# A change to a kernel

A Trainium2 kernel in raw Bass. Each change is traced through the code before it is run; then its result is given, and at the end why.

## The inputs

From the reference program:

~~~python
kernel_name = 'mk_perceiver_d2_seqx_r8_8bb12e'
~~~

The reference program's inputs, by name, type and shape:

~~~text
x: float32 [2, 128, 256]
ctx_512: float32 [2, 2048, 64]
L0_xattn_Wq: float32 [256, 256]
L0_xattn_Wkv_expand: float32 [512, 64]
L0_xattn_Wout: float32 [256, 256]
L0_attn_W_qkvz: float32 [12288, 256]
L0_attn_W_ba: float32 [64, 256]
L0_attn_conv_w: float32 [8192, 4]
L0_attn_dt_bias: float32 [32]
L0_attn_A_log: float32 [32]
L0_attn_norm_w: float32 [128]
L0_attn_W_out: float32 [256, 4096]
L0_ffn_w1: float32 [1024, 256]
L0_ffn_w2: float32 [256, 1024]
L1_xattn_Wq: float32 [2048, 256]
L1_xattn_w_kc_q: float32 [16, 128, 192]
L1_xattn_w_kc_kv: float32 [16, 128, 64]
L1_xattn_W_qr: float32 [16, 192, 64]
L1_xattn_W_kr: float32 [16, 64, 64]
L1_xattn_Wo: float32 [256, 2048]
L1_attn_W_kv_down: float32 [256, 64]
L1_attn_W_k_nope: float32 [64, 512]
L1_attn_W_k_rope: float32 [64, 256]
L1_attn_W_v: float32 [64, 512]
L1_attn_W_q_down: float32 [256, 192]
L1_attn_W_q_nope: float32 [192, 2048]
L1_attn_W_q_rope: float32 [192, 1024]
L1_attn_W_o: float32 [2048, 256]
L1_ffn_Wg: float32 [8, 256]
L1_ffn_W1: float32 [896, 256]
L1_ffn_W2: float32 [256, 896]
L1_ffn_W3: float32 [896, 256]
L1_ffn_A1: float32 [8, 32, 256]
L1_ffn_B1: float32 [8, 896, 32]
L1_ffn_A2: float32 [8, 32, 896]
L1_ffn_B2: float32 [8, 256, 32]
L1_ffn_A3: float32 [8, 32, 256]
L1_ffn_B3: float32 [8, 896, 32]
~~~

## The kernel

This version passes the check below. Parts that the changes do not touch are left out, as marked.

~~~python
from contextlib import ExitStack
import concourse.bass as bass
from concourse import mybir
F32 = mybir.dt.float32
BF16 = mybir.dt.bfloat16
U32 = mybir.dt.uint32
ALU = mybir.AluOpType
ACT = mybir.ActivationFunctionType
AX = mybir.AxisListType.X
P = 128
B = 2
D = 256
DC = D // P
TOK = B * P
CTX = 2048
LAT = 64
# ... lines 17 to 25 left out
X_H, X_K, X_CQ, X_R = 16, 128, 192, 64
XQ = X_CQ // 2
KT = CTX // P
# ... lines 29 to 47 left out
        self.eng, self.sem, self.n, self.at, self.per = eng, sem, 0, None, 0
# ... lines 49 to 52 left out
    def enter(self, i, first, per):
        self.at, self.per, self.start = i, per, self.n
        self.n -= first * per
        self.shift = first * per
    def leave(self, turns):
        used = self.n + self.shift - self.start
        assert used == self.per, used
        self.n, self.at = self.start + self.per * turns, None
def build(nc, a, upto=6):
    ctx = ExitStack()
    def sem(name):
        return ctx.enter_context(nc.semaphore(name))
    def sb(name, shape, dt=F32):
        return ctx.enter_context(nc.sbuf_tensor(name, shape, dt))
    with ctx:
        bk = [ctx.enter_context(nc.psum_tensor(f"bank{i}", [P, 512], F32))[:] for i in range(4)]
        scores = ctx.enter_context(nc.psum_tensor("scores", [P, 4, 512], F32))
        bk += [scores[:, i, :] for i in range(4)]
        X = sb("X", [P, B, D])
        cst = sb("cst", [P, C_ALL])
        xn = sb("xn", [P, B, D])
        xnT = sb("xnT", [P, DC, TOK])
# ... lines 75 to 80 left out
        ident = cst[:, C_ID:C_ID + P]
        env = dict(locals())
        s = dict(
            x_in=sem("x_in"), cst_in=sem("cst_in"), ones_set=sem("ones_set"),
            ln_var=sem("ln_var"), ln_rstd=sem("ln_rstd"), ln_xn=sem("ln_xn"),
# ... lines 86 to 100 left out
            nc.vector.tensor_scalar(veps[:], mv[:, :, 1], 1e-5, None, ALU.add).then_inc(s["ln_var"], 1)
# ... lines 102 to 107 left out
            nc.gpsimd.tensor_tensor(rstd[:], veps[:], mhalf[:, 0:B], ALU.pow).then_inc(s["ln_rstd"], 1)
# ... lines 109 to 118 left out
        env.update(ln_vector=ln_vector, ln_gpsimd=ln_gpsimd, ln_tensor=ln_tensor, ln_scalar=ln_scalar, turned=turned)
        kept, bc = ctx.enter_context(ExitStack()), ctx.enter_context(ExitStack())
        def sb_kept(name, shape, dt=F32):
            return kept.enter_context(nc.sbuf_tensor(name, shape, dt))
        def sb_bc(name, shape, dt=F32):
            return bc.enter_context(nc.sbuf_tensor(name, shape, dt))
        env["w_d"] = early_d(a, sb_kept, sb_bc, sem, nc, env["pool_link"])
# ... lines 126 to 140 left out
            def _(sp):
                sp.dma_start(X[:], a["x"].rearrange("b t d -> t b d")).then_inc(s["x_in"], 16)
                sp.dma_start(cst[:, 0:C_LV], a["cst"][:, 0:C_LV]).then_inc(s["cst_in"], 16)
                sp.wait_ge(s["x_in"], 16)
                sp.wait_ge(s["cst_in"], 16)
            @block.vector
            def _(dve):
                dve.memset(ones[:], 1.0)
                dve.memset(mhalf[:], -0.5)
# ... lines 150 to 161 left out
                    def _(dve):
                        for used in env["used"]:
                            dve.sem_clear(used)
        with nc.Block() as block:
            @block.sync
            def _(sp):
                sp.dma_start(a["out"].rearrange("b t d -> t b d"), X[:]).then_inc(s["out_done"], 16)
                sp.wait_ge(s["out_done"], 16)
def stage_a(nc, a, env, own):
    X, xnT, bk, ident, cst, s = (env[k] for k in ("X", "xnT", "bk", "ident", "cst", "s"))
    link = env["dve_link"]
    def sb(name, shape, dt=F32):
        return own.enter_context(nc.sbuf_tensor("a_" + name, shape, dt))
    def sem(name):
        env["used"].append(own.enter_context(nc.semaphore("a_" + name)))
        return env["used"][-1]
# ... lines 178 to 180 left out
    wkv = sb("wkv", [LAT, 2 * D])
    wo = sb("wo", [P, DC, D])
# ... lines 183 to 187 left out
    S = sb("S", [P, B, 4, 4, P])
    nmax = sb("nmax", [P, B, 4, 4])
    sums = sb("sums", [P, B, 4, 4])
    rec = sb("rec", [P, B, 4, 4])
    PT = sb("PT", [P, B, 4, 4, P])
# ... lines 193 to 195 left out
    sc_mm, sc_masked, nmax_done, exp_done, tr_mm, tr_cp = (sem(n) for n in "sc_mm sc_masked nmax_done exp_done tr_mm tr_cp".split())
    rec_done, pv_mm, o_cp, ot_mm, ot_cp, y_mm = (sem(n) for n in "rec_done pv_mm o_cp ot_mm ot_cp y_mm".split())
    with nc.Block() as block:
        @block.sync
        def _(sp):
            for t, d in ((ctxT, "a_ctxT"), (wq, "a_wq"), (wkv, "a_wkv"), (wo, "a_wo")):
                sp.dma_start(t[:], a[d]).then_inc(loads, 16)
            env["prefetch"](sp, "a")
        @block.gpsimd
        def _(pool):
            pool.memset(wq_pad[:], 0.0).then_inc(padded, 1)
            pool.memset(wk_pad[:], 0.0).then_inc(padded, 1)
            env["ln_gpsimd"](0)
            pool.wait_ge(padded, 2)
            pool.wait_ge(loads, 64)
            pool.tensor_copy(wk_pad[:, :, 0:A_HD], wkv[:, 0:D].rearrange("p (h e) -> p h e", h=A_H)).then_inc(padded, 1)
            for c in range(DC):
                pool.tensor_copy(wq_pad[:, c, :, 0:A_HD],
                                 wq[:, c, :].rearrange("p (h e) -> p h e", h=A_H)).then_inc(padded, 1)
# ... lines 215 to 317 left out
        wo=[sb(f"b_wo{x}", [P, RATIO, D]) for x in range(2)], wba=sb("b_wba", [P, DC, 2 * G_V]),
        dtb=sb("b_dtb", [P, G_V]), alog=sb("b_alog", [P, G_V]), normw=sb("b_normw", [P, 1]),
        w_in=sem("b_w_in"), small_in=sem("b_small_in"), slab_in=[sem(f"b_slab_in{x}") for x in range(2)],
# ... lines 321 to 332 left out
def stage_b(nc, a, env, own):
    X, xnT, bk, ident, cst, s, mhalf, ones = (env[k] for k in ("X", "xnT", "bk", "ident", "cst", "s", "mhalf", "ones"))
    vlink, plink, alink = env["dve_link"], env["pool_link"], env["act_link"]
# ... lines 336 to 340 left out
    def sb(name, shape, dt=F32):
        return own.enter_context(nc.sbuf_tensor("b_" + name, shape, dt))
    def two(name, shape):
        return [sb(f"{name}{x}", shape) for x in range(2)]
    def sem(name):
        env["used"].append(own.enter_context(nc.semaphore("b_" + name)))
        return env["used"][-1]
    w = env["w_b"]
    slab, wz, wo, wba, dtb, alog, normw = w["slab"], w["wz"], w["wo"], w["wba"], w["dtb"], w["alog"], w["normw"]
    w_in, small_in, slab_in, wz_in, wo_in = w["w_in"], w["small_in"], w["slab_in"], w["wz_in"], w["wo_in"]
# ... lines 351 to 364 left out
    r2, vi = sb("r2", [P, 2, B]), sb("vi", [P, 2, B])
# ... lines 366 to 388 left out
    with nc.Block() as block:
# ... lines 390 to 437 left out
            def body(i, more):
                if more:
                    for x in range(2):
                        pool.wait_ge(y_mm, 12 * i + 2 * LAST - 1 + x)
                        pool.tensor_tensor(T[x][:], I4[:], I4[:], ALU.mult).then_inc(t_reset, 1)
                    norm(i + 1)
                else:
                    env["w_d"]["rotate_latents"]()
                for x in range(2):
                    pool.wait_ge(h_var, 2 * i + x + 1)
                    pool.tensor_tensor(hr[x][:], hv[x][:], mhalf[:, 0:4], ALU.pow).then_inc(h_pow, 1)
# ... lines 449 to 466 left out
            def project(i, x, chunks=range(4)):
                if 0 in chunks:
                    pe.wait_ge(slab_in[x], 16 * i + 16)
                    if x or not isinstance(i, int) or i > 0:
                        pe.wait_ge(pads_cp, 2 * i + x)
                for ch in chunks:
                    for c in range(DC):
                        last = pe.matmul(PJ[ch // 2][:, ch % 2 * TOK:(ch % 2 + 1) * TOK],
                                         slab[x][:, (c * 4 + ch) * P:(c * 4 + ch + 1) * P], xnT[:, c, :],
                                         start=(c == 0), stop=(c == DC - 1))
                if 3 in chunks:
                    last.then_inc(proj_mm, 1)
# ... lines 479 to 738 left out
        def _(dve):
# ... lines 740 to 795 left out
            def keys(i):
# ... lines 797 to 828 left out
            def body(i, more):
# ... lines 830 to 884 left out
def stage_c(nc, a, env, own):
    X, bk, cst, s, xn, mhalf, ones = (env[k] for k in ("X", "bk", "cst", "s", "xn", "mhalf", "ones"))
    link, alink, plink = env["dve_link"], env["act_link"], env["pool_link"]
    FC = C_IN // P
    def sb(name, shape, dt=F32):
        return own.enter_context(nc.sbuf_tensor("c_" + name, shape, dt))
    def sem(name):
        env["used"].append(own.enter_context(nc.semaphore("c_" + name)))
        return env["used"][-1]
    w, w_in = env["w_c"]["w"], env["w_c"]["w_in"]
# ... lines 895 to 903 left out
    xq_done, tr_mm, tr_cp, h_mm, h_done, f_done, y_mm, idb = (sem(n) for n in "xq_done tr_mm tr_cp h_mm h_done f_done y_mm idb".split())
    TOT = [bk[1][:, 0:1], bk[7][:, 0:1]]
    with nc.Block() as block:
        @block.gpsimd
        def _(pool):
            env["ln_gpsimd"](2)
            pool.wait_ge(ss_done, 1)
            pool.tensor_tensor(rn[:, 0, :], ssg[:, 0, :], mhalf[:, 0:B], ALU.pow).then_inc(rn_done, 1)
            for b in range(B):
                pool.wait_ge(ss_done, b + 2)
                pool.tensor_tensor(rn[:, 1, b:b + 1], ssg[:, 1, b:b + 1], mhalf[:, 0:1], ALU.pow).then_inc(rn_done, 1)
        @block.scalar
        def _(act):
# ... lines 917 to 936 left out
        def _(pe):
# ... lines 938 to 956 left out
            for n in range(2):
# ... lines 958 to 961 left out
                last.then_inc(tr_mm, 1)
# ... lines 963 to 968 left out
            last.then_inc(y_mm, 1)
        @block.vector
        def _(dve):
            dve.tensor_copy(identb[:], cst[:, C_ID:C_ID + P]).then_inc(idb, 1)
            env["ln_vector"](2)
            def quantise(k, src, n, first, end, turn):
# ... lines 975 to 977 left out
                dve.wait_ge(rn_done, turn)
                for b in range(first, end):
                    link(dve.tensor_scalar(xs[:, b, 0:n], src[:, b, :], rn[:, k, b:b + 1], float(n) ** 0.5, ALU.mult, ALU.mult))
                link(dve.tensor_reduce(am[:, k, bs], xs[:, bs, 0:n], AX, ALU.max, apply_absolute_value=True))
                link(dve.tensor_scalar(am[:, k, bs], am[:, k, bs], 1e-5, None, ALU.max))
                link(dve.reciprocal(sc[:, k, bs], am[:, k, bs]))
                link(dve.tensor_scalar(sc[:, k, bs], sc[:, k, bs], 127.0, None, ALU.mult))
                for b in range(first, end):
                    link(dve.tensor_scalar(xr[:, b, 0:n], xs[:, b, 0:n], sc[:, k, b:b + 1], ROUND, ALU.mult, ALU.add))
                    link(dve.tensor_scalar(xr[:, b, 0:n], xr[:, b, 0:n], -ROUND, 127.0, ALU.add, ALU.min))
                    dve.tensor_scalar(xq[:, b, 0:n], xr[:, b, 0:n], -128.0, None, ALU.max).then_inc(xq_done, 1)
            def product_scale(k):
                dve.tensor_scalar(f[:, k, :], am[:, k, :], wmean[:, k:k + 1], 1.0 / 127.0, ALU.mult, ALU.mult).then_inc(f_done, 1)
            def quantise_weights(k):
                dve.wait_ge(tot_mm, k + 1)
                link(dve.tensor_scalar(wmean[:, k:k + 1], TOT[k], 1.0 / (C_IN * D), 1e-5, ALU.mult, ALU.max))
                link(dve.reciprocal(wscale[:, k:k + 1], wmean[:, k:k + 1]))
                link(dve.tensor_scalar(wr[k][:], w[k][:], wscale[:, k:k + 1], ROUND, ALU.mult, ALU.add))
                link(dve.tensor_scalar(wr[k][:], wr[k][:], -ROUND, 1.0, ALU.add, ALU.min))
                dve.tensor_scalar(wq[k][:], wr[k][:], -1.0, None, ALU.max).then_inc(wq_done, 1)
            quantise_weights(0)
            quantise(0, xn, D, 0, B, 1)
            product_scale(0)
            quantise_weights(1)
            for b in range(B):
                quantise(1, H, C_IN, b, b + 1, b + 2)
            product_scale(1)
            dve.wait_ge(f_done, 2)
            dve.wait_ge(y_mm, 1)
            for b in range(B):
# ... lines 1008 to 1358 stand in the diff
        wkvd=sb("e_wkvd", [P, DC, LAT]), wqd=sb("e_wqd", [P, DC, E_QR]),
        wkn=sb("e_wkn", [LAT, E_KV * E_NOPE]), wv=sb("e_wv", [LAT, E_KV * E_V]),
        wkr=sb("e_wkr", [LAT, E_KV, 2, 2, E_ROPE]),
        wqn=sb("e_wqn", [QH, 2, E_H * E_NOPE]),
        wqr=sb("e_wqr", [QH, 2, 2, E_H, E_ROPE]),
        wo=sb("e_wo", [P, E_H, D]), w_in=sem("e_w_in"), loads=5 + 2 * 3 + 2 * 3 + 1)
    def load(sp):
        for t, d in ((w["wkvd"], "e_wkvd"), (w["wqd"], "e_wqd"), (w["wkn"], "e_wkn"), (w["wv"], "e_wv"), (w["wqn"], "e_wqn")):
            sp.dma_start(t[:], a[d]).then_inc(w["w_in"], 16)
        kr = a["e_wkr"].rearrange("l (n e) -> l n e", n=E_KV)
        for twice in range(2):
            sp.dma_start(w["wkr"][:, :, 0, twice, :], kr).then_inc(w["w_in"], 16)
            for half in range(2):
                sp.dma_start(w["wkr"][:, :, 1, twice, half * RH:(half + 1) * RH], kr[:, :, (1 - half) * RH:(2 - half) * RH]).then_inc(w["w_in"], 16)
        for c in range(2):
            qr = a["e_wqr"][:, c, :].rearrange("p (h e) -> p h e", h=E_H)
            sp.dma_start(w["wqr"][:, c, 0], qr).then_inc(w["w_in"], 16)
            for half in range(2):
                sp.dma_start(w["wqr"][:, c, 1, :, half * RH:(half + 1) * RH], qr[:, :, (1 - half) * RH:(2 - half) * RH]).then_inc(w["w_in"], 16)
        sp.dma_start(w["wo"][:], a["e_wo"]).then_inc(w["w_in"], 16)
    w["load"] = load
    return w
def stage_e(nc, a, env, own):
    X, xnT, bk, ident, cst, s = (env[k] for k in ("X", "xnT", "bk", "ident", "cst", "s"))
    link = env["dve_link"]
    QH, RH = E_QR // 2, E_ROPE // 2
    NP = E_REP // 2
    def sb(name, shape, dt=F32):
        return own.enter_context(nc.sbuf_tensor("e_" + name, shape, dt))
    def two(name, shape):
        return [sb(f"{name}{x}", shape) for x in range(2)]
    def sem(name):
        env["used"].append(own.enter_context(nc.semaphore("e_" + name)))
        return env["used"][-1]
    w = env["w_e"]
    wkvd, wqd, wkn, wv, wkr, wqn, wqr, wo, w_in = w["wkvd"], w["wqd"], w["wkn"], w["wv"], w["wkr"], w["wqn"], w["wqr"], w["wo"], w["w_in"]
# ... lines 1395 to 1399 left out
    r1, r2 = sb("r1", [P, TOK]), sb("r2", [P, TOK])
    S, PT, oT = (two(n, [P, E_REP, P]) for n in ("S", "PT", "oT"))
    nmax, sums, rec = (two(n, [P, E_REP]) for n in ("nmax", "sums", "rec"))
    (kz, c_mm, c_cp, v_mm, v_cp, kn_mm, kr_mm, qn_mm, qr_mm, kn_cp, kr_cp, qn_cp, qr_cp, sc_mm, masked, nmax_done, exp_done,
     rec_done, norm_done, tr_mm, tr_cp, pv_mm, pv_cp, y_mm, x_acc) = (sem(n) for n in (
# ... lines 1405 to 1407 left out
    scale = (E_NOPE + E_ROPE) ** -0.5
    with nc.Block() as block:
        @block.sync
        def _(sp):
            env["prefetch"](sp, "e")
        @block.gpsimd
        def _(pool):
            env["ln_gpsimd"](4)
            for x in range(2):
                for hh in range(2):
                    pool.memset(krT[hh][x][:], 0.0).then_inc(kz, 1)
        @block.tensor
        def _(pe):
# ... lines 1421 to 1433 left out
            def project(n):
# ... lines 1435 to 1463 left out
            for n in range(E_KV):
# ... lines 1465 to 1470 left out
                for b in range(B):
                    if n:
                        pe.wait_ge(pv_cp, B * (n - 1) + b + 1)
                    tok = slice(b * P, (b + 1) * P)
# ... lines 1475 to 1498 left out
        def _(act):
# ... lines 1500 to 1516 left out
            for n in range(E_KV):
                for b in range(B):
                    act.wait_ge(nmax_done, B * n + b + 1)
                    for j in range(E_REP):
                        last = act.activation(S[b][:, j, :], S[b][:, j, :], ACT.Exp, bias=nmax[b][:, j:j + 1],
                                              accum_out=sums[b][:, j:j + 1])
# ... lines 1523 to 1531 left out
        def _(dve):
# ... lines 1533 to 1596 left out
def stage_f(nc, a, env, own):
    X, xnT, bk, ident, cst, s = (env[k] for k in ("X", "xnT", "bk", "ident", "cst", "s"))
    link = env["dve_link"]
# ... lines 1600 to 1602 left out
    def sb(name, shape, dt=F32):
        return own.enter_context(nc.sbuf_tensor("f_" + name, shape, dt))
    def sem(name):
        env["used"].append(own.enter_context(nc.semaphore("f_" + name)))
        return env["used"][-1]
    w = env["w_f"]
    wg, w1, w3, a1, a3, b1, b3, w2, a2, b2, w_in = w["wg"], w["w1"], w["w3"], w["a1"], w["a3"], w["b1"], w["b3"], w["w2"], w["a2"], w["b2"], w["w_in"]
    nm, sums, rs = sb("nm", [P, B]), sb("sums", [P, B]), sb("rs", [P, B])
# ... lines 1611 to 1621 left out
     rw_done, rw_mm, rw_cp, x2_done, x2s_done, a2_mm, a2_done, ams_done, y_mm) = (sem(n) for n in (
         "lg_mm nm_done ex_done mk_done mt_mm mt_cp a_mm am_done base_mm base_cp x1_mm x3_mm h1_done h3_done g_done gated "
         "rw_done rw_mm rw_cp x2_done x2s_done a2_mm a2_done ams_done y_mm").split())
# ... lines 1625 to 1629 left out
        def _(pool):
            env["ln_gpsimd"](5)
# ... lines 1632 to 1784 left out
    for half in range(2):
# ... lines 1786 to 1859 left out
~~~

## The check

Each version is built for the chip and then run in the instruction-level simulator with its race detector on. The run must end, and the outputs must be finite and agree with the reference within bounds. A version can fail by a data race, a semaphore race, a deadlock, NaN or inf, wrong values, a read of memory that it has not written, or a refusal by the build. The simulator fills memory that was never written with NaN and refuses most reads of bytes that still belong to an earlier tile.

## Change 1, to the kernel above

~~~diff
--- before.py
+++ after.py
@@ -1008,351 +1008,355 @@
                 link(dve.scalar_tensor_tensor(X[:, b, :], bk[6][:, b * D:(b + 1) * D], f[:, 1, b:b + 1], X[:, b, :], ALU.mult, ALU.add))
 def early_d(a, sb, sb_bc, sem, nc, link):
     w = dict(
-        KV=sb("d_KV", [P, KT, B, 2, LAT]), w128=[sb(f"d_w128{x}", [P, DC * X_K + X_CQ]) for x in range(2)],
-        w64=[sb(f"d_w64{x}", [X_R, X_CQ + LAT]) for x in range(2)], raw=sb_bc("d_raw", [P, KT, B, LAT]),
+        KV=sb("d_KV", [P, KT, B * LAT + 2]), w128=[sb(f"d_w128{x}", [P, DC * X_K + X_CQ]) for x in range(4)],
+        w64=[sb(f"d_w64{x}", [X_R, X_CQ + LAT]) for x in range(4)], raw=sb_bc("d_raw", [P, KT, B, LAT]),
         swapped=sb_bc("d_swapped", [P, KT, B, LAT]), rope=sb_bc("d_rope", [P, 2, KT, LAT]),
-        raw_in=sem("d_raw_in"), rope_in=sem("d_rope_in"), kv_done=sem("d_kv_done"), w_in=[sem(f"d_w_in{x}") for x in range(2)])
+        raw_in=sem("d_raw_in"), rope_in=sem("d_rope_in"), kv_one=sem("d_kv_one"), kv_done=sem("d_kv_done"),
+        w_in=[sem(f"d_w_in{x}") for x in range(4)])
     def load(sp):
         sp.dma_start(w["raw"][:], a["d_ctx"]).then_inc(w["raw_in"], 16)
         sp.dma_start(w["rope"][:], a["rope"]).then_inc(w["rope_in"], 16)
-        for x in range(2):
+        for x in range(4):
             sp.dma_start(w["w128"][x][:], a["d_w128"][x]).then_inc(w["w_in"][x], 16)
             sp.dma_start(w["w64"][x][:], a["d_w64"][x]).then_inc(w["w_in"][x], 16)
     def rotate_latents():
         HL = LAT // 2
         cos, sin = (w["rope"][:, k].unsqueeze(2).to_broadcast([P, KT, B, LAT]) for k in range(2))
+        for at in (0, B * LAT + 1):
+            nc.gpsimd.memset(w["KV"][:, :, at:at + 1], 1.0).then_inc(w["kv_one"], 1)
         nc.gpsimd.wait_ge(w["raw_in"], 16)
         nc.gpsimd.wait_ge(w["rope_in"], 16)
         nc.gpsimd.tensor_tensor(w["swapped"][:, :, :, 0:HL], w["raw"][:, :, :, HL:LAT], sin[:, :, :, 0:HL], ALU.mult)
         link(nc.gpsimd.tensor_tensor(w["swapped"][:, :, :, HL:LAT], w["raw"][:, :, :, 0:HL], sin[:, :, :, HL:LAT], ALU.mult))
         link(nc.gpsimd.tensor_tensor(w["raw"][:], w["raw"][:], cos, ALU.mult))
-        twice = [w[name][:].rearrange("p t b d -> p (t b) d").unsqueeze(2).to_broadcast([P, KT * B, 2, LAT]) for name in ("raw", "swapped")]
-        nc.gpsimd.tensor_tensor(w["KV"][:].rearrange("p t b h d -> p (t b) h d"), *twice, ALU.add).then_inc(w["kv_done"], 1)
+        nc.gpsimd.wait_ge(w["kv_one"], 2)
+        nc.gpsimd.tensor_tensor(w["KV"][:, :, 1:1 + B * LAT].rearrange("p t (b d) -> p t b d", b=B), w["raw"][:], w["swapped"][:], ALU.add).then_inc(w["kv_done"], 1)
     w.update(load=load, rotate_latents=rotate_latents)
     return w
 def stage_d(nc, a, env, own):
     X, xnT, bk, ident, cst, s, scores = (env[k] for k in ("X", "xnT", "bk", "ident", "cst", "s", "scores"))
-    link, alink = env["dve_link"], env["act_link"]
-    HP = X_H // 2
-    KG = KT // 4
+    link = env["dve_link"]
+    G = X_H // 2
+    STEPS = G * B * 4
+    AHEAD = 10
+    ROWS = LAT + 1
     def sb(name, shape, dt=F32):
         return own.enter_context(nc.sbuf_tensor("d_" + name, shape, dt))
-    def two(name, shape, dt=F32):
-        return [sb(f"{name}{x}", shape, dt) for x in range(2)]
+    def several(name, n, shape):
+        return [sb(f"{name}{x}", shape) for x in range(n)]
     def sem(name):
         env["used"].append(own.enter_context(nc.semaphore("d_" + name)))
         return env["used"][-1]
     KV, w128, w64, w_in = env["w_d"]["KV"], env["w_d"]["w128"], env["w_d"]["w64"], env["w_d"]["w_in"]
-    KHM = two("KHM", [P, CTX], BF16)
-    KLH = two("KLH", [P, CTX], BF16)
-    kh, km, kr = two("kh", [P, 512], BF16), two("km", [P, 512], BF16), two("kr", [P, 512])
-    qh, wc = sb("qh", [P, TOK]), sb("wc", [XQ, 2, P])
-    r1, r2, qr = sb("r1", [XQ, 2, TOK]), sb("r2", [XQ, 2, TOK]), sb("qr", [XQ, 2, TOK])
-    QHH, QMM, QHL = two("QHH", [P, TOK], BF16), two("QMM", [P, TOK], BF16), two("QHL", [P, TOK], BF16)
-    qres = sb("qres", [P, TOK])
-    Pr = two("Pr", [P, CTX])
-    Pt = [sb(f"Pt{g}", [P, 4, P]) for g in range(KG)]
-    nm2, negm, sums, rc = sb("nm2", [P, B, 2]), sb("negm", [P, B]), sb("sums", [P, B]), sb("rc", [P, B])
+    KM = sb("KM", [P, CTX])
+    KA = several("KA", B, [ROWS, CTX])
+    QA, QM = several("QA", 3, [ROWS, B, TOK]), several("QM", 3, [P, TOK])
+    qh, wc = several("qh", 2, [P, TOK]), several("wc", 2, [XQ, 2, LAT])
+    r1, r2, qr = (several(n, 2, [XQ, 2, TOK]) for n in ("r1", "r2", "qr"))
+    PT = several("PT", 2, [P, 4, TOK])
+    nm, negm = sb("nm", [P, 2, B, 2, 4]), sb("negm", [P, 2, B * 2])
+    rec = sb("rec", [P, B, 2])
     ctxc = sb("ctxc", [P, B, X_H * LAT])
     wkv, wo = sb("wkv", [X_K, X_H, LAT]), sb("wo", [P, X_H, D])
-    ccT, wlo = two("ccT", [P, TOK]), sb("wlo", [P, HP, D])
-    tail_in = sem("tail_in")
-    (kvt_mm, kh_done, kr_done, k_high, km_done, k_done, qh_done, f1_mm, f1_cp, f2_mm, rope_done, f3_mm, q_done, sc_mm, max_done, exp_done, rc_done, tr_mm,
-     tr_act, tr_dve, pv_mm, ev_done) = (sem(n) for n in (
-         "kvt_mm kh_done kr_done k_high km_done k_done qh_done f1_mm f1_cp f2_mm rope_done f3_mm q_done sc_mm max_done exp_done rc_done tr_mm "
-         "tr_act tr_dve pv_mm ev_done").split())
-    KB = [bk[0], bk[1], bk[2]]
-    TP, CT, FB = [bk[0], bk[1]], bk[2], bk[3]
-    def pairs(eng, body):
-        body(0, True, False)
-        with eng.Fori(1, HP - 1) as p:
-            body(p, False, False)
-        body(HP - 1, False, True)
+    ccT, wlo = sb("ccT", [P, G, TOK]), sb("wlo", [P, G, D])
+    (tail_in, ka_in, ones_set, kt_mm, kt_cp, f1_mm, f1_cp, f2_mm, rope_mul, rope_done, f3_mm, q_done, mx_mm, mx_done,
+     negm_done, row_mm, row_cp, st_mm, exp_done, pv_mm, rec_done, ev_done, w_mm, w_cp, ct_mm, ct_cp, y_mm) = (sem(n) for n in (
+         "tail_in ka_in ones_set kt_mm kt_cp f1_mm f1_cp f2_mm rope_mul rope_done f3_mm q_done mx_mm mx_done "
+         "negm_done row_mm row_cp st_mm exp_done pv_mm rec_done ev_done w_mm w_cp ct_mm ct_cp y_mm").split())
+    MX, PV, FB = [bk[0], bk[1]], bk[2], bk[3]
+    KB = [bk[4], bk[5], bk[6], bk[0]]
+    ST = [scores[:, 0:2, :].rearrange("p g k -> p (g k)"), scores[:, 2:4, :].rearrange("p g k -> p (g k)")]
+    Y = [bk[4], bk[5]]
+    def front_bank(h):
+        return PV if h in (1, 3) else FB
+    def front_at(n):
+        g, k = n // 8 + 2, n % 8
+        return (2 * g + k // 3, k % 3) if g < G and k < 6 else None
+    def fold_at(n):
+        return {47 + k: k for k in range(7)}.get(n, 7 if n == 55 else None)
+    def turn_at(n):
+        return n - 56 if 56 <= n < 63 else None
     with nc.Block() as block:
         @block.sync
         def _(sp):
+            sp.wait_ge(kt_cp, 4)
+            for b in range(B):
+                sp.dma_start(KA[b][0:LAT, :], KM[b * LAT:(b + 1) * LAT, :]).then_inc(ka_in, 16)
+            def next_weights(h):
+                sp.wait_ge(f2_mm, h - 3)
+                sp.dma_start(w128[h % 4][:], a["d_w128"][h]).then_inc(w_in[h % 4], 16)
+                sp.dma_start(w64[h % 4][:], a["d_w64"][h]).then_inc(w_in[h % 4], 16)
+            for h in range(4, 8):
+                next_weights(h)
             sp.dma_start(wo[:], a["d_wo"]).then_inc(tail_in, 16)
             sp.dma_start(wkv[:], a["d_wkv"]).then_inc(tail_in, 16)
             env["prefetch"](sp, "d")
-            with sp.Fori(0, HP - 1) as p:
-                for x in range(2):
-                    sp.wait_ge(f2_mm, 2 * p + x + 1)
-                    sp.dma_start(w128[x][:], a["d_w128"][bass.ds(2 * p + 2 + x, 1)].rearrange("h p n -> (h p) n")).then_inc(w_in[x], 16)
-                    sp.dma_start(w64[x][:], a["d_w64"][bass.ds(2 * p + 2 + x, 1)].rearrange("h p n -> (h p) n")).then_inc(w_in[x], 16)
+            for h in range(8, X_H):
+                next_weights(h)
         @block.gpsimd
         def _(pool):
             env["ln_gpsimd"](3)
+            pool.wait_ge(s["ln_rstd"], 4)
+            for b in range(B):
+                pool.memset(KA[b][LAT:ROWS, :], 1.0).then_inc(ones_set, 1)
+            pool.wait_ge(ones_set, B)
+            for h in range(X_H):
+                x = h % 2
+                pool.wait_ge(rope_mul, h + 1)
+                if h >= 2:
+                    pool.wait_ge(f3_mm, h - 1)
+                pool.tensor_tensor(qr[x][:], r1[x][:], r2[x][:], ALU.add).then_inc(rope_done, 1)
         @block.tensor
         def _(pe):
-            def turn_keys(k):
-                if k >= 3:
-                    pe.wait_ge(kr_done, k - 2)
-                    pe.wait_ge(kh_done, k - 2)
+            pe.wait_ge(env["w_d"]["kv_done"], 1)
+            for k in range(4):
                 for j in range(4):
-                    last = pe.transpose(KB[k % 3][:, j * P:(j + 1) * P],
-                                        KV[:, 4 * (k % 4) + j, k // 4].rearrange("p h d -> p (h d)"), ident)
-                last.then_inc(kvt_mm, 1)
-            pe.wait_ge(env["w_d"]["kv_done"], 1)
-            for k in range(3):
-                turn_keys(k)
+                    last = pe.transpose(KB[k][:, j * P:(j + 1) * P], KV[:, 4 * k + j, 1:1 + B * LAT], ident)
+                last.then_inc(kt_mm, 1)
             env["ln_tensor"](3)
             pe.wait_ge(s["ln_xT"], env["turned"](3))
-            def front1(p, x):
-                h = 2 * p + x
-                pe.wait_ge(w_in[x], 32 * p + 32)
-                pe.wait_ge(q_done, h)
+            def front1(h):
+                x, bank = h % 4, front_bank(h)
+                pe.wait_ge(w_in[x], 32 * (h // 4) + 32)
+                if h >= 4:
+                    pe.wait_ge(q_done, h)
+                elif h >= 2:
+                    pe.wait_ge(q_done, h - 1)
                 for c in range(DC):
-                    pe.matmul(FB[:, 0:TOK], w128[x][:, c * X_K:(c + 1) * X_K], xnT[:, c, :], start=(c == 0), stop=(c == DC - 1))
+                    pe.matmul(bank[:, 0:TOK], w128[x][:, c * X_K:(c + 1) * X_K], xnT[:, c, :], start=(c == 0), stop=(c == DC - 1))
                 for half in range(2):
-                    last = pe.matmul(FB[0:XQ, TOK + half * P:TOK + (half + 1) * P].rearrange("p (b d) -> p b d", b=B),
-                                     w64[x][:, half * XQ:(half + 1) * XQ],
-                                     w64[x][:, X_CQ:].unsqueeze(1).to_broadcast([X_R, B, LAT]), start=True, stop=True)
+                    last = pe.matmul(bank[0:XQ, TOK + half * LAT:TOK + (half + 1) * LAT], w64[x][:, half * XQ:(half + 1) * XQ],
+                                     w64[x][:, X_CQ:], start=True, stop=True)
                 last.then_inc(f1_mm, 1)
-            def front2(p, x):
-                pe.wait_ge(f1_cp, 2 * p + x + 1)
+            def front2(h):
+                x, bank = h % 4, front_bank(h)
+                pe.wait_ge(f1_cp, h + 1)
                 for half in range(2):
-                    last = pe.matmul(FB[0:XQ, half * TOK:(half + 1) * TOK], w128[x][:, DC * X_K + half * XQ:DC * X_K + (half + 1) * XQ],
-                                     qh[:], start=True, stop=True)
+                    last = pe.matmul(bank[0:XQ, half * TOK:(half + 1) * TOK], w128[x][:, DC * X_K + half * XQ:DC * X_K + (half + 1) * XQ],
+                                     qh[h % 2][:], start=True, stop=True)
                 last.then_inc(f2_mm, 1)
-            def front3(p, x):
-                pe.wait_ge(rope_done, 2 * p + x + 1)
+            def front3(h):
+                x, bank = h % 2, front_bank(h)
+                pe.wait_ge(rope_done, h + 1)
                 for half in range(2):
-                    last = pe.matmul(FB[:, 0:TOK], wc[:, half, :], qr[:, half, :], start=(half == 0), stop=(half == 1))
+                    pe.matmul(bank[0:LAT, 0:TOK], wc[x][:, half, :], qr[x][:, half, :], start=(half == 0), stop=(half == 1))
+                for half in range(2):
+                    last = pe.matmul(bank[LAT:P, 0:P], wc[x][:, half, :], qr[x][:, half, P:TOK], start=(half == 0), stop=(half == 1))
                 last.then_inc(f3_mm, 1)
-            def turn(m, b, g):
-                if g >= 2:
-                    pe.wait_ge(tr_act, 2 * m + g - 1)
-                elif not (isinstance(m, int) and m == 0):
-                    pe.wait_ge(tr_dve, 2 * m + g - 1)
+            def front(h, part):
+                (front1, front2, front3)[part](h)
+            def maxima(m):
+                g, hh, c = m // 8, m % 8 // 4, m % 4
+                keys, q = slice(c * 512, (c + 1) * 512), slice(hh * P, (hh + 1) * P)
+                pe.wait_ge(q_done, 2 * g + hh + 1)
+                if m:
+                    pe.wait_ge(mx_done, 2 * m - 1)
+                pe.matmul(MX[0], QA[g % 3][0:LAT, 0, q], KM[0:LAT, keys], start=True, stop=True).then_inc(mx_mm, 1)
+                if m:
+                    pe.wait_ge(mx_done, 2 * m)
+                pe.matmul(MX[1], QM[g % 3][LAT:P, q], KM[LAT:P, keys], start=True, stop=True).then_inc(mx_mm, 1)
+            def rows(g):
+                pe.wait_ge(negm_done, g + 1)
+                pe.wait_ge(q_done, min(2 * g + 4, X_H))
+                if g == G - 1:
+                    pe.wait_ge(w_cp, 7)
+                for k in range(2 * B):
+                    last = pe.matmul(FB[LAT:ROWS, k * P:(k + 1) * P], negm[:, g % 2, k:k + 1], ident, start=True, stop=True)
+                last.then_inc(row_mm, 1)
+            def score(n):
+                g, b, t = n // 8, n // 4 % 2, n % 4
+                if n == 0:
+                    pe.wait_ge(ka_in, 16 * B)
+                    pe.wait_ge(ones_set, B)
+                if n % 8 == 0:
+                    pe.wait_ge(row_cp, g + 1)
+                if n >= 2:
+                    pe.wait_ge(exp_done, n - 1)
                 for j in range(4):
-                    at = (4 * g + j) * P
-                    last = pe.transpose(TP[g % 2][:, j * P:(j + 1) * P], Pr[b][:, at:at + P], ident)
-                last.then_inc(tr_mm, 1)
-            def weigh(m, b):
-                pe.wait_ge(ev_done, m)
-                for g in range(KG):
-                    pe.wait_ge(tr_act if g < 2 else tr_dve, 2 * m + g % 2 + 1)
-                    for j in range(4):
-                        t = 4 * g + j
-                        last = pe.matmul(CT[:, 0:LAT], Pt[g][:, j, :], KV[:, t, b, 0, :], start=(t == 0), stop=(t == KT - 1))
-                last.then_inc(pv_mm, 1)
-            front1(0, 0)
-            turn_keys(3)
-            front2(0, 0)
-            turn_keys(4)
-            front3(0, 0)
-            turn_keys(5)
-            def body(p, first, last_pair):
-                for x in range(2):
-                    for b in range(B):
-                        n = 4 * p + 2 * x + b
-                        nxt = (p, 1) if x == 0 else (p + 1, 0)
-                        more = not (last_pair and x == 1)
-                        pe.wait_ge(q_done, 2 * p + x + 1)
-                        pe.wait_ge(exp_done, n)
-                        before = not (first and x == 0 and b == 0)
-                        if first and x == 0 and b == 1:
-                            pe.wait_ge(kr_done, 2 * KG)
-                        if before:
-                            turn(n - 1, 1 - b, 0)
-                            turn(n - 1, 1 - b, 1)
-                        if first and x == 0:
-                            pe.wait_ge(k_done, KG * (b + 1))
-                        tok = slice(b * P, (b + 1) * P)
-                        for g in range(KG):
-                            keys = slice(g * 512, (g + 1) * 512)
-                            pe.matmul(scores[:, g, :], QHH[x][:, tok], KHM[b][:, keys], start=True, stop=False)
-                            pe.matmul(scores[:, g, :], QMM[x][:, tok], KHM[b][:, keys], start=False, stop=False)
-                            pe.matmul(scores[:, g, :], QHL[x][:, tok], KLH[b][:, keys], start=False, stop=True).then_inc(sc_mm, 1)
-                        if first and x == 0 and b == 0:
-                            turn_keys(6)
-                            turn_keys(7)
-                        if before:
-                            turn(n - 1, 1 - b, 2)
-                            turn(n - 1, 1 - b, 3)
-                        if more and b == 0:
-                            front1(*nxt)
-                        if more and b == 1:
-                            front3(*nxt)
-                        if before:
-                            weigh(n - 1, 1 - b)
-                        if more and b == 0:
-                            front2(*nxt)
-            pairs(pe, body)
-            pe.wait_ge(exp_done, 4 * HP)
-            for g in range(KG):
-                turn(4 * HP - 1, 1, g)
-            weigh(4 * HP - 1, 1)
+                    key = (4 * t + j) * P
+                    last = pe.matmul(ST[n % 2][:, j * TOK:(j + 1) * TOK], KA[b][:, key:key + P], QA[g % 3][:, b, :], start=True, stop=True)
+                last.then_inc(st_mm, 1)
+            def weigh(n):
+                g, b, t = n // 8, n // 4 % 2, n % 4
+                pe.wait_ge(exp_done, n + 1)
+                if t == 0 and n:
+                    pe.wait_ge(ev_done, n // 4)
+                for j in range(4):
+                    for hh in range(2):
+                        last = pe.matmul(PV[:, hh * ROWS:(hh + 1) * ROWS], PT[n % 2][:, j, hh * P:(hh + 1) * P], KV[:, 4 * t + j, b * ROWS:(b + 1) * ROWS],
+                                         start=(t + j + hh == 0), stop=(t == 3 and j == 3), skip_group_check=True)
+                if t == 3:
+                    last.then_inc(pv_mm, 1)
+            def fold(k):
+                if k == 0:
+                    pe.wait_ge(tail_in, 32)
+                    pe.wait_ge(row_cp, G - 1)
+                elif k == 7:
+                    pe.wait_ge(row_cp, G)
+                else:
+                    pe.wait_ge(w_cp, k)
+                for hh in range(2):
+                    last = pe.matmul(FB[hh * LAT:(hh + 1) * LAT, 0:D], wkv[:, 2 * k + hh, :], wo[:, 2 * k + hh, :], start=True, stop=True)
+                last.then_inc(w_mm, 1)
+            def turn(k):
+                pe.wait_ge(ev_done, 2 * k + 2)
+                if k:
+                    pe.wait_ge(ct_cp, k)
+                else:
+                    pe.wait_ge(w_cp, G)
+                for b in range(B):
+                    last = pe.transpose(FB[:, b * P:(b + 1) * P], ctxc[:, b, k * P:(k + 1) * P], ident)
+                last.then_inc(ct_mm, 1)
+            def project(k):
+                for b in range(B):
+                    last = pe.matmul(Y[b][:, 0:D], ccT[:, k, b * P:(b + 1) * P], wlo[:, k, :], start=(k == 0), stop=(k == G - 1))
+                if k == G - 1:
+                    last.then_inc(y_mm, 1)
+            pe.wait_ge(kt_cp, 4)
+            front1(0)
+            front1(1)
+            front2(0)
+            front2(1)
+            front3(0)
+            maxima(0)
+            front3(1)
+            front1(2)
+            maxima(1)
+            front1(3)
+            front2(2)
+            maxima(2)
+            front2(3)
+            maxima(3)
+            front3(2)
+            maxima(4)
+            front3(3)
+            for m in range(5, 8):
+                maxima(m)
+            maxima(8)
+            rows(0)
+            maxima(9)
+            score(0)
+            for n in range(STEPS):
+                if n + AHEAD < 8 * G:
+                    maxima(n + AHEAD)
+                if front_at(n):
+                    front(*front_at(n))
+                if fold_at(n) is not None:
+                    fold(fold_at(n))
+                if n % 8 == 6 and n // 8 + 1 < G:
+                    rows(n // 8 + 1)
+                if turn_at(n) is not None:
+                    turn(turn_at(n))
+                if n + 1 < STEPS:
+                    score(n + 1)
+                weigh(n)
+            pe.wait_ge(ct_cp, G - 1)
+            for k in range(4):
+                project(k)
+            turn(G - 1)
+            for k in range(4, G - 1):
+                project(k)
+            pe.wait_ge(ct_cp, G)
+            project(G - 1)
         @block.scalar
         def _(act):
-            def split_keys(k):
-                b, keys, bank = k // 4, slice(k % 4 * 512, (k % 4 + 1) * 512), KB[k % 3]
-                act.wait_ge(kvt_mm, k + 1)
-                if k >= 2:
-                    act.wait_ge(kr_done, k - 1)
-                act.copy(kh[k % 2][:], bank).then_inc(kh_done, 1)
-                act.wait_ge(kh_done, k + 1)
-                act.copy(KHM[b][0:LAT, keys], kh[k % 2][0:LAT, :])
-                act.copy(KLH[b][LAT:P, keys], kh[k % 2][LAT:P, :]).then_inc(k_high, 1)
-            split_keys(0)
-            split_keys(1)
-            split_keys(2)
             env["ln_scalar"](3)
-            def front1(p, x):
-                act.wait_ge(f1_mm, 2 * p + x + 1)
-                act.copy(qh[:], FB[:, 0:TOK])
-                act.copy(wc[:].rearrange("p f d -> p (f d)"), FB[0:XQ, TOK:2 * TOK]).then_inc(f1_cp, 1)
-            def front3(p, x):
-                act.wait_ge(f3_mm, 2 * p + x + 1)
-                act.copy(QHL[x][0:LAT, :], FB[0:LAT, 0:TOK])
-                act.copy(QHH[x][:], FB[:, 0:TOK]).then_inc(qh_done, 1)
-            def keep(m, h, b):
-                act.wait_ge(rc_done, m + 1)
-                act.wait_ge(pv_mm, m + 1)
-                at = slice(h * LAT, (h + 1) * LAT) if isinstance(h, int) else bass.ds(h * LAT, LAT)
-                act.activation(ctxc[:, b, at], CT[:, 0:LAT], ACT.Copy, scale=rc[:, b:b + 1]).then_inc(ev_done, 1)
-            def turn(m):
-                for g in range(2):
-                    act.wait_ge(tr_mm, 4 * m + g + 1)
-                    act.copy(Pt[g][:].rearrange("p j q -> p (j q)"), TP[g]).then_inc(tr_act, 1)
-            front1(0, 0)
-            split_keys(3)
-            front3(0, 0)
-            split_keys(4)
-            split_keys(5)
-            def body(p, first, last_pair):
-                for x in range(2):
-                    for b in range(B):
-                        n = 4 * p + 2 * x + b
-                        nxt = (p, 1) if x == 0 else (p + 1, 0)
-                        more = not (last_pair and x == 1)
-                        if not (first and x == 0 and b == 0):
-                            turn(n - 1)
-                        if first and x == 0 and b == 0:
-                            split_keys(6)
-                            split_keys(7)
-                        if more:
-                            (front1 if b == 0 else front3)(*nxt)
-                        act.wait_ge(max_done, n + 1)
-                        act.activation(Pr[b][:], scores[:].rearrange("p g k -> p (g k)"), ACT.Exp, bias=negm[:, b:b + 1],
-                                       accum_out=sums[:, b:b + 1]).then_inc(exp_done, 1)
-                        if not (first and x == 0 and b == 0):
-                            keep(n - 1, 2 * p + x - (b == 0), 1 - b)
-            pairs(act, body)
-            turn(4 * HP - 1)
-            keep(4 * HP - 1, X_H - 1, 1)
+            def front1(h):
+                x, bank = h % 2, front_bank(h)
+                act.wait_ge(f1_mm, h + 1)
+                act.copy(qh[x][:], bank[:, 0:TOK])
+                act.copy(wc[x][:].rearrange("p f d -> p (f d)"), bank[0:XQ, TOK:TOK + 2 * LAT]).then_inc(f1_cp, 1)
+            def front3(h):
+                g, hh, bank = h // 2, h % 2, front_bank(h)
+                q = slice(hh * P, (hh + 1) * P)
+                act.wait_ge(f3_mm, h + 1)
+                act.copy(QA[g % 3][0:LAT, :, q], bank[0:LAT, 0:TOK].rearrange("p (b t) -> p b t", b=B))
+                act.copy(QM[g % 3][LAT:P, q], bank[LAT:P, 0:P]).then_inc(q_done, 1)
+            def rows(g):
+                act.wait_ge(row_mm, g + 1)
+                act.copy(QA[g % 3][LAT:ROWS, :, :].rearrange("p b t -> p (b t)"), FB[LAT:ROWS, :]).then_inc(row_cp, 1)
+            for h in range(2):
+                front1(h)
+            front3(0)
+            front3(1)
+            front1(2)
+            front1(3)
+            front3(2)
+            front3(3)
+            rows(0)
+            for n in range(STEPS):
+                act.wait_ge(st_mm, n + 1)
+                act.activation(PT[n % 2][:].rearrange("p j t -> p (j t)"), ST[n % 2], ACT.Exp).then_inc(exp_done, 1)
+                if front_at(n) and front_at(n)[1] != 1:
+                    h, part = front_at(n)
+                    (front1 if part == 0 else front3)(h)
+                k = fold_at(n)
+                if k is not None:
+                    act.wait_ge(w_mm, k + 1)
+                    act.copy(wlo[:, k, :], FB[:, 0:D]).then_inc(w_cp, 1)
+                if n % 8 == 6 and n // 8 + 1 < G:
+                    rows(n // 8 + 1)
         @block.vector
         def _(dve):
+            for k in range(4):
+                dve.wait_ge(kt_mm, k + 1)
+                dve.tensor_copy(KM[:, k * 512:(k + 1) * 512], KB[k]).then_inc(kt_cp, 1)
             env["ln_vector"](3)
-            def split_keys(k):
-                b, keys, kx = k // 4, slice(k % 4 * 512, (k % 4 + 1) * 512), k % 2
-                dve.wait_ge(kh_done, k + 1)
-                dve.tensor_tensor(kr[kx][:], KB[k % 3], kh[kx][:], ALU.subtract).then_inc(kr_done, 1)
-                dve.wait_ge(kr_done, k + 1)
-                dve.tensor_copy(KHM[b][LAT:P, keys], kr[kx][LAT:P, :])
-                dve.tensor_copy(km[kx][0:LAT, :], kr[kx][0:LAT, :]).then_inc(km_done, 1)
-                dve.wait_ge(km_done, k + 1)
-                dve.wait_ge(k_high, k + 1)
-                dve.tensor_tensor(KLH[b][0:LAT, keys], kr[kx][0:LAT, :], km[kx][0:LAT, :], ALU.subtract).then_inc(k_done, 1)
-            def split_queries(p, x):
-                dve.wait_ge(qh_done, 2 * p + x + 1)
-                link(dve.tensor_tensor(qres[:], FB[:, 0:TOK], QHH[x][:], ALU.subtract))
-                link(dve.tensor_copy(QMM[x][:], qres[:]))
-                dve.tensor_tensor(QHL[x][LAT:P, :], qres[LAT:P, :], QMM[x][LAT:P, :], ALU.subtract).then_inc(q_done, 1)
-            for k in range(4):
-                split_keys(k)
-            def rotate(p, x):
-                dve.wait_ge(f2_mm, 2 * p + x + 1)
-                q = FB[0:XQ].rearrange("p (f t) -> p f t", f=2)
+            def rotate(h):
+                x, bank = h % 2, front_bank(h)
+                q = bank[0:XQ].rearrange("p (f t) -> p f t", f=2)
                 cq = cst[0:XQ, C_CQ:C_CQ + 2 * TOK].rearrange("p (f t) -> p f t", f=2)
                 sq = cst[0:XQ, C_SQ:C_SQ + 2 * TOK].rearrange("p (f t) -> p f t", f=2)
-                dve.tensor_tensor(r1[:], q, cq, ALU.mult)
+                dve.wait_ge(f2_mm, h + 1)
+                if h >= 2:
+                    dve.wait_ge(rope_done, h - 1)
+                dve.tensor_tensor(r1[x][:], q, cq, ALU.mult)
                 for half in range(2):
-                    last = dve.tensor_tensor(r2[:, half, :], q[:, 1 - half, :], sq[:, half, :], ALU.mult)
-                link(last)
-                dve.tensor_tensor(qr[:], r1[:], r2[:], ALU.add).then_inc(rope_done, 1)
-            def turn(m):
-                for g in range(2, KG):
-                    dve.wait_ge(tr_mm, 4 * m + g + 1)
-                    dve.tensor_copy(Pt[g][:].rearrange("p j q -> p (j q)"), TP[g % 2]).then_inc(tr_dve, 1)
-            rotate(0, 0)
-            split_keys(4)
-            split_queries(0, 0)
-            split_keys(5)
-            def body(p, first, last_pair):
-                for x in range(2):
-                    for b in range(B):
-                        n = 4 * p + 2 * x + b
-                        nxt = (p, 1) if x == 0 else (p + 1, 0)
-                        more = not (last_pair and x == 1)
-                        if b == 1 and more:
-                            rotate(*nxt)
-                        for k in range(2):
-                            dve.wait_ge(sc_mm, 4 * n + 2 * k + 2)
-                            last = dve.tensor_reduce(nm2[:, b, k:k + 1], scores[:, 2 * k:2 * k + 2, :].rearrange("p g k -> p (g k)"),
-                                                     AX, ALU.max, negate=True)
-                        link(last)
-                        dve.tensor_tensor(negm[:, b:b + 1], nm2[:, b, 0:1], nm2[:, b, 1:2], ALU.min).then_inc(max_done, 1)
-                        if not (first and x == 0 and b == 0):
-                            dve.wait_ge(exp_done, n)
-                            dve.reciprocal(rc[:, 1 - b:2 - b], sums[:, 1 - b:2 - b]).then_inc(rc_done, 1)
-                            turn(n - 1)
-                        if first and x == 0 and b == 0:
-                            split_keys(6)
-                            split_keys(7)
-                        if b == 1 and more:
-                            split_queries(*nxt)
-            body(0, True, False)
-            per = 10
-            with dve.Fori(1, HP - 1) as p:
-                link.enter(p, 1, per)
-                body(p, False, False)
-                link.leave(HP - 2)
-            body(HP - 1, False, True)
-            dve.wait_ge(exp_done, 4 * HP)
-            dve.reciprocal(rc[:, 1:2], sums[:, 1:2]).then_inc(rc_done, 1)
-            turn(4 * HP - 1)
-    ct_mm, ct_cp, w_mm, w_cp, y_mm = (sem(n) for n in "ct_mm ct_cp w_mm w_cp y_mm".split())
-    with nc.Block() as block:
-        @block.tensor
-        def _(pe):
-            pe.wait_ge(tail_in, 32)
-            for q in range(HP + 1):
-                if q < HP:
-                    if q >= 2:
-                        pe.wait_ge(ct_cp, q - 1)
-                    for b in range(B):
-                        last = pe.transpose(bk[q % 2][:, b * P:(b + 1) * P], ctxc[:, b, q * P:(q + 1) * P], ident)
-                    last.then_inc(ct_mm, 1)
-                    if q >= 2:
-                        pe.wait_ge(w_cp, q - 1)
-                    for hh in range(2):
-                        last = pe.matmul(bk[2 + q % 2][hh * LAT:(hh + 1) * LAT, 0:D], wkv[:, 2 * q + hh, :], wo[:, 2 * q + hh, :],
-                                         start=True, stop=True)
-                    last.then_inc(w_mm, 1)
-                if q >= 1:
-                    k = q - 1
-                    pe.wait_ge(ct_cp, k + 1)
-                    pe.wait_ge(w_cp, k + 1)
-                    for b in range(B):
-                        last = pe.matmul(bk[4 + b][:, 0:D], ccT[k % 2][:, b * P:(b + 1) * P], wlo[:, k, :],
-                                         start=(k == 0), stop=(k == HP - 1))
-                    last.then_inc(y_mm, 1)
-        @block.scalar
-        def _(act):
-            for k in range(HP):
-                act.wait_ge(w_mm, k + 1)
-                act.copy(wlo[:, k, :], bk[2 + k % 2][:, 0:D]).then_inc(w_cp, 1)
-        @block.vector
-        def _(dve):
-            for k in range(HP):
+                    last = dve.tensor_tensor(r2[x][:, half, :], q[:, 1 - half, :], sq[:, half, :], ALU.mult)
+                last.then_inc(rope_mul, 1)
+            def maxima(m):
+                g, hh, c = m // 8, m % 8 // 4, m % 4
+                for b in range(B):
+                    dve.wait_ge(mx_mm, 2 * m + b + 1)
+                    dve.tensor_reduce(nm[:, g % 2, b, hh, c:c + 1], MX[b], AX, ALU.max, negate=True).then_inc(mx_done, 1)
+                if m % 8 == 7:
+                    dve.wait_ge(mx_done, 2 * m + 2)
+                    dve.tensor_reduce(negm[:, g % 2, :], nm[:, g % 2].rearrange("p b h c -> p (b h) c"), AX, ALU.min).then_inc(negm_done, 1)
+            def evacuate(q):
+                g, b = q // 2, q % 2
+                pv = PV[:, 0:2 * ROWS].rearrange("p (h e) -> p h e", h=2)
+                dve.wait_ge(pv_mm, q + 1)
+                one, first = (0, 1) if b == 0 else (LAT, 0)
+                dve.reciprocal(rec[:, b, :], pv[:, :, one]).then_inc(rec_done, 1)
+                dve.wait_ge(rec_done, q + 1)
+                dve.tensor_tensor(ctxc[:, b, g * P:(g + 1) * P].rearrange("p (h e) -> p h e", h=2), pv[:, :, first:first + LAT],
+                                  rec[:, b, :].unsqueeze(2).to_broadcast([P, 2, LAT]), ALU.mult).then_inc(ev_done, 1)
+            def turn(k):
                 dve.wait_ge(ct_mm, k + 1)
-                if k >= 2:
-                    dve.wait_ge(y_mm, k - 1)
-                dve.tensor_copy(ccT[k % 2][:], bk[k % 2][:, 0:TOK]).then_inc(ct_cp, 1)
-            dve.wait_ge(y_mm, HP)
-            for b in range(B):
-                link(dve.tensor_tensor(X[:, b, :], X[:, b, :], bk[4 + b][:, 0:D], ALU.add))
+                dve.tensor_copy(ccT[:, k, :], FB[:, 0:TOK]).then_inc(ct_cp, 1)
+            rotate(0)
+            rotate(1)
+            maxima(0)
+            maxima(1)
+            rotate(2)
+            maxima(2)
+            rotate(3)
+            for m in range(3, AHEAD):
+                maxima(m)
+            for n in range(STEPS):
+                if n and n % 4 == 0:
+                    evacuate(n // 4 - 1)
+                if n + AHEAD < 8 * G:
+                    maxima(n + AHEAD)
+                if front_at(n) and front_at(n)[1] == 1:
+                    rotate(front_at(n)[0])
+                if turn_at(n) is not None:
+                    turn(turn_at(n))
+            evacuate(2 * G - 1)
+            turn(G - 1)
+            dve.wait_ge(y_mm, 1)
+            for b in range(B):
+                link(dve.tensor_tensor(X[:, b, :], X[:, b, :], Y[b][:, 0:D], ALU.add))
 def early_e(a, sb, sem):
     QH, RH = E_QR // 2, E_ROPE // 2
     w = dict(
~~~

### Trace

1. The diff, in order.
- `early_d`: `KV` becomes [P, 16, 130] with ones columns; four `w128`/`w64`/`w_in` slots; new `kv_one`.
- Buffers: `KM`, `KA`, three `QA`/`QM`, paired `qh wc r1 r2 qr`, `PT`, `nm negm rec`, `ccT` [P, 8, 256]. Banks: `MX` 0/1, `PV` 2, `FB` 3, `KB` 4,5,6,0, `ST` 4-5/6-7, `Y` 4/5.
- Sync: `KM`→`KA` DMAs, `next_weights`.
- GpSimd: ones row of `KA`, `qr` add.
- PE, ACT, DVE: unrolled 64-step schedule; the tail block and its barrier are folded in.

2. `KV`. Columns 0 and 129 get ones, 1..128 the latents; `kv_done` follows `wait_ge(w["kv_one"], 2)`. Batch 0 reads 0..64 (one at 0), batch 1 reads 65..129 (one at 64), as `evacuate` expects. The semaphore set-up lines are left out.

3. Key transposes. Who reuses banks 4, 5, 6, 0 after them? The DVE copies precede `ln_vector(3)` and signal `kt_cp`. The banks of `ln_tensor` are left out. `maxima(0)` into bank 0 follows `pe.wait_ge(kt_cp, 4)`. The `KA` DMA writes rows 0..63 after `kt_cp` 4, GpSimd writes row 64, and `score(0)` waits `ka_in` 32 and `ones_set` 2.

4. Prologue fronts: heads 0 and 2 use bank 3, heads 1 and 3 use bank 2.
- `front1(2)` waits `q_done` 1, so ACT has finished `front3(0)` in bank 3. `front1(3)` waits `q_done` 2.
- `front2(h)` waits `f1_cp` h+1. `front3(h)` waits `rope_done` h+1, which follows `rope_mul` h+1, the DVE read of the bank.
- `r1[x]` is rewritten after `rope_done` h-1, `qr[x]` after `f3_mm` h-1. `qh[x]`/`wc[x]` are rewritten after `f1_mm` h+1, later on PE than `front3(h-2)`; the Trainium skill, TensorE: Matmul & The Clock Gate, states that matmuls finish in program order.
- First `weigh(0)` into bank 2 waits `exp_done` 1, and ACT's FIFO has `front3(3)` before it.
- Deadlock test: DVE `rotate(2)` follows DVE `maxima(1)` (`mx_mm` 4), which PE issues before `front2(2)`. PE `maxima(2)` needs `mx_done` 3, 4, already given. `rotate(3)` needs `front2(3)`, issued after `maxima(2)`. `maxima(8)` needs `q_done` 3, `rows(0)` needs `q_done` 4 and `negm_done` 1. All are reachable.

5. Bank 3 in the loop.
- n=0: `front1(4)` writes bank 3, which ACT read in `rows(0)`. Its own wait, `q_done` 4, is too early, but `score(0)` earlier on PE waited `row_cp` 1. Later groups: `score(8g)`, issued at n=8g-1, waits `row_cp` g+1 before `front1` at n=8g.
- n=3: `front1(5)` waits `q_done` 5. n=6: `rows(1)` waits `q_done` 6, signalled by ACT `front3(5)` at n=5.
- Last fronts at n=40..45 (heads 14, 15). `rows(6)` at n=46 waits `q_done` 16. `fold(0)` at 47 waits `row_cp` 7. Folds 1..6 at n=48..53 wait `w_cp` k. `rows(7)` at 54 waits `w_cp` 7, `fold(7)` at 55 waits `row_cp` 8, `turn(0)` at 56 waits `w_cp` 8, `turn(k)` waits `ct_cp` k. The chain is unbroken.

6. Three-slot `QA`/`QM`. ACT `front3(2g+4)` at n=8g+2 overwrites the slot of group g-1. Its scores ended at n=8g-2, earlier on PE than the signal `f3_mm`. Row 64 of `QA[g%3]` is written by `rows(g)` while rows 0..63 are read by maxima; the partitions are disjoint. `maxima(16)` at n=6 needs `q_done` 5, `maxima(20)` at n=10 needs 6; both exist by n=5.

7. `nm`, `negm`, `rec`. `negm[:, g%2]` for group g+2 is written at m=8g+23. PE read it in `rows(g)` at n=8g-2, and `mx_mm` for m comes at n=8g+13. `rows(g)` needs `negm_done` g+1 from m=8g+7, issued at n=8g-3, one step earlier.
- Is `nm` overwritten under the `negm` reduce? The write for group g+2 waits `mx_mm` 16g+33, raised at n=8g+6, after PE waited `negm_done` g+1 at n=8g-2.
- `rec[:, b]` is rewritten at q+2 after `pv_mm` q+3, behind PE's `ev_done` wait.
- Order (b h) of `negm` matches `QA` row layout b·256+hh·128.

8. `ST`, `PT`, `PV`. `score(n)` waits `exp_done` n-1, the last reader of `ST[n%2]`. Exp n overwrites `PT[n%2]` after `st_mm` n+1. `score(n)` is issued at step n-1, `weigh(n-2)` at step n-2, so the read precedes the signal. `weigh` at t=0 waits `ev_done` n//4; DVE `evacuate(n//4-1)` stands first in its step n and needs only `weigh(n-1)`. `turn(k)` needs `ev_done` 2k+2; for k=6 at n=62 that is 14, given at n=56. `turn(7)` needs 16, given after DVE `turn(6)`.

9. Accumulation in `PV`. Two groups share bank 2, columns 0..64 and 65..129, with `start` only on the first matmul. The Trainium skill, PSUM — Partial Sum Buffer, gives this idiom as valid for disjoint columns: the second group finds cleared bits and overwrites. In `front3`, the two groups sit in different quadrants and run one after the other.

10. Row tiles. `maxima` uses rows 0..63 into bank 0 and rows 64..127 into bank 1, so different banks. `score` contracts over 65 rows into banks 4..7; `ST` slices of 256 columns stay in one bank. `rows` outputs at partition 64, a legal start.

11. `Y` in banks 4 and 5, which are `ST[0]`. `project(0)` follows `weigh(63)`, which waited `exp_done` 64. It also waits `ct_cp` 7, and `w_cp` 8 was seen at `turn(0)`. The final add waits `y_mm` 1.

12. Weight slots. `next_weights(4)` waits `f2_mm` 1, the last read of slot 0, and `front1(4)` waits `w_in[0]` 64. Can 32 be met by mixed increments? The second pair is issued only after `f2_mm` 1, which follows PE's wait for 32. h=15 waits `f2_mm` 12, then 128 on slot 3. `wo`/`wkv` share `tail_in`, waited at 32. The `prefetch` body is left out.

13. Values. The score matmul adds ones × (−max), computed from the same fp32 operands, so exponents are near or below 0 and the ones column gives a positive sum. `QM` rows 64..127 hold batch-1 queries against `KM` rows 64..127.

14. Space per partition. New stage bytes: `KM` 8192, `KA` 16384, `QA` 6144, `QM` 3072, `qh` 2048, `wc` 1024, rope triple 12288, `PT` 8192, `ccT` 8192, about 65.5 KB. Removed: 16384 + 8192 + 1024 + 1024 + 6144 + 3072 + 1024 + 16384 + 8192 + 2048, about 63.5 KB. Kept: `KV` falls 16384→8320, weights grow 3584+2048. Stage d is roughly level and other stages shrink.

15. Weighing. No printed access lacks an ordering, no wait is unreachable, and operands are legal. The riskiest new accesses are `front1` into bank 3 after ACT's row copy, closed by `pe.wait_ge(row_cp, g + 1)` in `score`, and the shared `PV` bank, closed by the single `start`. Residual risk lies in tolerance and the omitted layer-norm lines. The forecast is a pass.

Verdict before the run: it passes the check (chance of passing: 71 in 100).

### Result

The version passed the check. It also gave the right result on a Trainium2 chip.

## Why change 1 passed

A near version failed with a data race:

~~~text
RaceCondition: Serialization hazard (Pool instruction with Q7 core 0 writing SBUF partitions 64-79 then Pool instruction with Q7 core 4 writing SBUF partitions 64-79): the earlier instruction is Pool instruction #86 and engine Pool is only synchronized with Pool instructions through #84 when the current instruction issues; two Q7 cores both reading, or both writing, the same 16 SBUF partitions at the same time can corrupt data and hang the Pool engine (seen on trn2 hardware). Make the Pool engine wait for the earlier instruction's completion before it issues the current one.
Earlier instruction:
[cut]
~~~

From that version to this one:

~~~diff
--- before.py
+++ after.py
@@ -1096,7 +1096,9 @@
         @block.gpsimd
         def _(pool):
+            env["ln_gpsimd"](3)
+            pool.wait_ge(s["ln_rstd"], 4)
             for b in range(B):
                 pool.memset(KA[b][LAT:ROWS, :], 1.0).then_inc(ones_set, 1)
-            env["ln_gpsimd"](3)
+            pool.wait_ge(ones_set, B)
             for h in range(X_H):
                 x = h % 2
~~~

The weak place is the new GpSimd block of `stage_d`, where `pool.memset(KA[b][LAT:ROWS, :], 1.0)` writes partition 64 alone. The deciding rule comes from the message: two Q7 cores must not write the same 16 partitions at once, and here core 0 wrote 64-79 before core 4 did.

The near version issued both memsets and then `env["ln_gpsimd"](3)` with no wait on `ones_set`. Instruction #86 is likely the second memset (core 0). The later one is likely the `pow` into `rstd` (core 4), whose body is partly left out.

This version orders both neighbours:
- `pool.wait_ge(s["ln_rstd"], 4)` puts the `pow` before the memsets.
- `pool.wait_ge(ones_set, B)` puts the memsets before the first add into `qr[x]`, whose 96 partitions cover 64-79.

Dropping either wait alone: not run. Before the change, `ln_gpsimd(3)` stood alone in that block.

The Trainium skill, GPSIMD Engine Reference, says consecutive Pool instructions do not order the cores. It warns only of stale reads. The message goes further: it covers write against write. The near version on a chip: not run.

The trace in hindsight. The trace closed the PSUM and cross-engine risks but never examined the place that broke in the near version. Step 3 checked only the reader of the ones row (`ones_set` 2 in `score(0)`), not the Pool neighbours of the memsets. Step 15 therefore omitted `wait_ge(s["ln_rstd"], 4)` and `wait_ge(ones_set, B)`. Steps 5, 8 and 9 carried the forecast, and their counts hold.

Step 6 is false in "while rows 0..63 are read by maxima": `rows(g)` waits `negm_done` g+1, so that slot's maxima are finished, and the maxima then running read slot (g+1)%3.

Steps 2, 3 and 12 left omitted lines open. The result settles those and the tolerance doubt.

To carry over. When a change adds a GpSimd write that starts at partition 64, check the Pool instructions before and after it in which another Q7 core writes partitions 64-79, even in other tensors, for a wait on the earlier one's completion.
